# A change to a kernel

A Trainium2 kernel in raw Bass. Each change is traced through the code before it is run; then its result is given, and at the end why.

## The inputs

The reference program's inputs, by name, type and shape:

~~~text
L0_attn_x: float32 [8, 1024, 256]
L0_attn_W1: float32 [256, 1024]
L0_attn_b1: float32 [1024]
L0_attn_W2: float32 [256, 256]
L0_attn_b2: float32 [256]
L0_attn_gamma: float32 [256]
L0_attn_beta: float32 [256]
L0_ffn_ln1_g: float32 [256]
L0_ffn_ln1_b: float32 [256]
L0_ffn_w1: float32 [1024, 256]
L0_ffn_b1: float32 [1024]
L0_ffn_ln2_g: float32 [1024]
L0_ffn_ln2_b: float32 [1024]
L0_ffn_w2: float32 [256, 1024]
L0_ffn_b2: float32 [256]
~~~

## The kernel

This version passes the check below.

~~~python
import numpy as np
import concourse.bass as bass
from concourse import mybir
from contextlib import ExitStack
F32 = mybir.dt.float32
F32R = mybir.dt.float32r
BF16 = mybir.dt.bfloat16
ALU = mybir.AluOpType
ACT = mybir.ActivationFunctionType
P = 128
NB, SEQ, D = 8, 1024, 256
HEADS, DH = 16, 16
HID = 1024
EPS = 1e-5
DC = D // P
HC = HID // P
T = SEQ // P
HPC = P // DH
HALF = 512
NH = SEQ // HALF
PAIR = 2 * P
NP = T // 2
PARTS = 3
QROWS = PARTS * DH
KROWS = (PARTS + 2) * DH
GROUPS = DC * NH * 2 * T
PHASE = GROUPS // DC
RUN = 2 * T
ROUND = 1.5 * 2.0 ** 23
SLOTS = {g: [] for g in range(GROUPS)}
def put(slot, kind, *args):
    SLOTS[slot].append((kind, *args))
put(0, "zt", 0), put(0, "zt", 1), put(1, "a", 0), put(2, "zt", 2), put(2, "zt", 3)
put(3, "vs", 1), put(3, "a", 1), put(4, "a", 2), put(5, "a", 3)
put(6, "k", 1, 0), put(7, "q", 1, 0), put(7, "u", 0, 0), put(8, "k", 1, 1), put(8, "u", 0, 1), put(9, "q", 1, 1)
put(10, "u", 1, 0), put(11, "u", 1, 1)
put(9, "hn", 0), put(10, "h", 0), put(11, "hn", 1), put(11, "px")
for _n in range(4):
    put(12 + _n // 2, "f1", _n // 2, _n % 2)
put(14, "h", 1)
GELU = [15, 24, 33, 42]
for _i, s in enumerate(GELU):
    put(s, "gelu", _i)
    if _i < NP - 1:
        for _n in range(4):
            put(s + _n // 2, "f1", 2 * _i + 2 + _n // 2, _n % 2)
    put(s + 1, "ln2", _i), put(s + 3, "nrm2", _i)
    if _i < NP - 2:
        put(s + 6, "hn", _i + 2), put(s + 7, "h", _i + 2)
    if _i != NP - 2:
        put(s + 4, "g", 2 * _i, 0), put(s + 5, "g", 2 * _i, 1), put(s + 7, "f2", 2 * _i)
        put(s + 7, "g", 2 * _i + 1, 0), put(s + 8, "g", 2 * _i + 1, 1), put(s + 9, "f2", 2 * _i + 1)
    else:
        put(s + 5, "g", 2 * _i, 0), put(s + 6, "g", 2 * _i, 1), put(s + 8, "f2", 2 * _i)
        put(s + 9, "g", 2 * _i + 1, 0), put(s + 9, "g", 2 * _i + 1, 1), put(s + 10, "f2", 2 * _i + 1)
put(40, "ln1"), put(50, "xn", 0)
for _i in range(NP):
    if _i < NP - 1:
        put(51 + _i, "xn", _i + 1)
    put(51 + _i, "xt", _i)
put(53, "k", 0, 0), put(54, "q", 0, 0), put(55, "k", 0, 1), put(56, "q", 0, 1)
for _i, s in enumerate((58, 59, 61, 62)):
    put(s, "v", _i)
put(63, "vs", 0)
POST = ("zt", "a")
def is_next(s):
    return s[0] in ("ln1", "xn", "xt", "v") or s[0] in ("k", "q") and s[1] == 0
FILLERS = ("zt", "a", "u", "h", "f1", "g", "f2", "xt", "k", "q", "v")
ORDER = [s for g in range(GROUPS) for s in SLOTS[g]]
PIECES = [s for s in ORDER if s[0] in FILLERS]
POS = {s: n for n, s in enumerate(PIECES)}
NPOST = sum(s[0] in POST for s in PIECES)
NNEXT = sum(is_next(s) for s in PIECES)
NPIECES = len(PIECES)
assert NPIECES % 2 == 0 and NPOST % 2 == 0 and NNEXT % 2 == 0
assert all(POS[s] < NPOST for s in PIECES if s[0] in POST)
assert all(POS[s] >= NPIECES - NNEXT for s in PIECES if is_next(s))
def bank_of(step):
    return POS[step] % 2
def turn_of(body, step):
    n = POS[step] // 2 + 1
    if isinstance(body, int) and body < 0:
        return n - (NPIECES - NNEXT) // 2
    base = body * (NPIECES // 2) + (NNEXT - NPOST) // 2
    if isinstance(body, int) and body == NB:
        base = base - NNEXT // 2
    return base + n
def hybrid_block_kernel(nc, x, W1, b1, b1c, W2, b2, gamc, betc, l1gc, l1bc, w1T, fb1, l2gc, l2bc, w2T, fb2, out):
    xv = x.rearrange("b (p t) d -> b p t d", p=P)
    ov = out.rearrange("b (p t) d -> b p t d", p=P)
    kd = [nc.dram_tensor(f"k_scratch{c}", [HPC, KROWS, SEQ], BF16, kind="Internal").ap() for c in range(DC)]
    qd = [nc.dram_tensor(f"q_scratch{c}", [HPC, QROWS, SEQ], BF16, kind="Internal").ap() for c in range(DC)]
    ctx = ExitStack()
    with ctx:
        top = [nc.sbuf_base + (-nc.sbuf_base) % 64]
        def at(name, shape, dt, offset):
            return nc.alloc_sbuf_tensor_at(name, shape, dt, offset=offset)
        def sb(name, shape, dt):
            offset = top[0]
            size = int(np.prod(shape[1:])) * (2 if dt == BF16 else 4)
            top[0] = offset + size + (-size) % 32
            return at(name, shape, dt, offset)
        QS = sb("QS", [P, HEADS, SEQ], BF16)
        KS = sb("KS", [P, HEADS, SEQ], BF16)
        V = sb("V", [P, T, HEADS // 2, 3 * DH], F32)
        uz_at = top[0]
        uz = sb("uz", [P, DC, SEQ], F32)
        attn_at = top[0]
        attn = sb("attn", [P, 2, 4, HALF], F32)
        W1h = sb("W1h", [P, DC, 4 * D], F32R)
        W1l = sb("W1l", [P, DC, 4 * D], F32R)
        Wq1 = sb("Wq1", [P, DC, HID], F32R)
        Wq2 = sb("Wq2", [P, HC, D], F32R)
        W2c = sb("W2c", [P, DC, D], F32)
        vraw = sb("vraw", [P, T, D], F32)
        xh_at = top[0]
        xh = sb("xh", [P, DC, SEQ], F32R)
        xl = sb("xl", [P, DC, SEQ], F32R)
        hid = at("hid", [P, 4, HID], F32, xh_at)
        hT_at = top[0]
        hTh = sb("hTh", [P, DC, PAIR], F32R)
        hTl = sb("hTl", [P, DC, PAIR], F32R)
        hgh = sb("hgh", [P, 2, HALF], F32R)
        hgl = sb("hgl", [P, 2, HALF], F32R)
        part_at = top[0]
        part = sb("part", [P, T, D], F32)
        xin = sb("xin", [P, T, D], F32)
        fb1b = sb("fb1b", [P, HID], F32)
        kst = sb("kst", [P, PARTS, HALF], BF16)
        qst = sb("qst", [P, PARTS, HALF], BF16)
        qkf = sb("qkf", [P, HALF], F32)
        normed = sb("normed", [P, 2, D], F32)
        tmp = sb("tmp", [P, HALF], F32)
        bvb = sb("bvb", [P, D], F32)
        cst = sb("cst", [P, D], F32)
        ident = sb("ident", [P, P], F32)
        b1s = sb("b1s", [P, 4 * DC], F32)
        gam = sb("gam", [P, DC], F32)
        bet = sb("bet", [P, DC], F32)
        l1g = sb("l1g", [P, DC], F32)
        l1b = sb("l1b", [P, DC], F32)
        l2g = sb("l2g", [P, HC], F32)
        l2b = sb("l2b", [P, HC], F32)
        epst = sb("epst", [P, 2 * T], F32)
        mhalf = sb("mhalf", [P, 2 * T], F32)
        st1 = sb("st1", [P, T, 6], F32)
        mv1 = sb("mv1", [P, T, 2], F32)
        rp1 = sb("rp1", [P, 2 * T], F32)
        rs1 = sb("rs1", [P, 2 * T], F32)
        st2 = sb("st2", [P, 2, 2, 6], F32)
        mv2 = sb("mv2", [P, 2, 2], F32)
        rp2 = sb("rp2", [P, 2], F32)
        rs2 = sb("rs2", [P, 2], F32)
        st3 = sb("st3", [P, 2, 6], F32)
        mv3 = sb("mv3", [P, T, 2], F32)
        rp3 = sb("rp3", [P, 2], F32)
        rs3 = sb("rs3", [P, T], F32)
        asum = sb("asum", [P, 2], F32)
        cm = sb("cm", [P, 2], F32)
        scl = sb("scl", [P, 2], F32)
        cq = sb("cq", [P, 2], F32)
        w1raw = at("w1raw", [P, DC, 4 * D], F32, attn_at)
        wfraw = at("wfraw", [P, DC, HID], F32, attn_at + 4 * DC * 4 * D)
        wsraw = at("wsraw", [P, HC, D], F32, hT_at)
        w2raw = at("w2raw", [P, DC * D], F32, hT_at + 4 * HC * D)
        b2b = at("b2b", [P, D], F32, hT_at + 4 * (HC + DC) * D)
        fb2b = at("fb2b", [P, D], F32, hT_at + 4 * (HC + DC + 1) * D)
        bcasts = at("bcasts", [P, DC + HC, P], F32, uz_at)
        ones = at("ones", [P, P], F32, uz_at + 4 * (DC + HC) * P)
        onesm = at("onesm", [P, P], F32, uz_at + 4 * (DC + HC + 1) * P)
        junk = at("junk", [P, HC * D], F32, part_at)
        w2g = tmp
        SP = ctx.enter_context(nc.psum_tensor("scores", [P, 4, HALF], F32))
        OP = ctx.enter_context(nc.psum_tensor("outs", [P, 2, HALF], F32))
        FP = ctx.enter_context(nc.psum_tensor("fill", [P, 2, HALF], F32))
        def sem(name):
            return ctx.enter_context(nc.semaphore(name))
        s_w1 = sem("w1_loaded")
        s_w1s = sem("w1_split")
        s_b1 = sem("projection_biases_loaded")
        s_wf = sem("wf_loaded")
        s_ws = sem("ws_loaded")
        s_vec = sem("vectors_loaded")
        s_abs = sem("abs_summed")
        s_tot = sem("abs_total")
        s_ident = sem("identity_made")
        s_const = sem("pool_constants")
        s_ones = sem("ones_made")
        s_bc = sem("setup_operands")
        s_cmm = sem("setup_products")
        s_setup = sem("setup_done")
        s_x = sem("x_loaded")
        s_norm = sem("normed_pair")
        s_mv1, s_rs1 = sem("input_moments"), sem("input_rstd")
        s_mv2, s_rs2 = sem("hidden_moments"), sem("hidden_rstd")
        s_mv3, s_rs3 = sem("z_moments"), sem("z_rstd")
        s_fill = [sem("filled0"), sem("filled1")]
        s_evac = [sem("evacuated0"), sem("evacuated1")]
        s_xh = sem("x_high_part")
        s_split = sem("qk_split")
        s_kw = sem("k_parts_written")
        s_qw = sem("q_parts_written")
        s_stack = [sem("stacked0"), sem("stacked1")]
        s_v = sem("v_ready")
        s_score = sem("scores_ready")
        s_silu = sem("attn_ready")
        s_av = sem("av_done")
        s_z = sem("z_ready")
        s_ht = sem("h_split")
        s_gelu = sem("gelu_done")
        s_hn = sem("hidden_normed")
        s_hg = sem("hidden_split")
        s_out = sem("out_written")
        block = ctx.enter_context(nc.Block())
        def wait_filled(eng, b, step):
            eng.wait_ge(s_fill[bank_of(step)], turn_of(b, step))
        def wait_evacuated(eng, b, step):
            eng.wait_ge(s_evac[bank_of(step)], turn_of(b, step))
        def steps(g, first, last):
            for s in SLOTS[g]:
                if first and s[0] in POST or last and (is_next(s) or s == ("vs", 0)):
                    continue
                yield s
        PRO = [s for s in ORDER if is_next(s) or s == ("vs", 0)]
        EPI = [s for s in ORDER if s[0] in POST]
        @block.sync
        def _(sp):
            def load_x(b):
                sp.dma_start(xin[:, :, :], xv[b, :, :, :]).then_inc(s_x, 16)
            def write_parts(b, c):
                if c == 0:
                    sp.wait_ge(s_stack[0], 96 * b)
                    sp.wait_ge(s_stack[1], 96 * b)
                for h in range(NH):
                    cols = slice(h * HALF, (h + 1) * HALF)
                    n = 2 * (NH * c + h)
                    sp.wait_ge(s_split, 8 * b + n + 1)
                    for r in range(PARTS + 2):
                        sp.dma_start(kd[c][:, r * DH:(r + 1) * DH, cols], kst[:, r % PARTS, :]).then_inc(s_kw, 16)
                    sp.wait_ge(s_split, 8 * b + n + 2)
                    for r in range(PARTS):
                        sp.dma_start(qd[c][:, r * DH:(r + 1) * DH, cols], qst[:, r, :]).then_inc(s_qw, 16)
            def load_stack(b, c, reused):
                sp.wait_ge(s_kw, 320 * b + 160 * (c + 1))
                sp.wait_ge(s_qw, 192 * b + 96 * (c + 1))
                if reused:
                    sp.wait_ge(s_score, 2 * GROUPS * (b - 1) + 2 * PHASE * (c + 1))
                heads = slice(c * HPC, (c + 1) * HPC)
                for i, first in enumerate((1, 2, 0)):
                    rows = QROWS if i < 2 else P - 2 * QROWS
                    dst = slice(i * QROWS, i * QROWS + rows)
                    sp.dma_start(KS[dst, heads, :],
                                 kd[c][:, first * DH:first * DH + rows, :].rearrange("h r n -> r h n")).then_inc(s_stack[c], 16)
                    sp.dma_start(QS[dst, heads, :],
                                 qd[c][:, 0:rows, :].rearrange("h r n -> r h n")).then_inc(s_stack[c], 16)
            def store(b):
                for i in range(2):
                    wait_evacuated(sp, b + 1, ("a", 2 * i + 1))
                    ts = slice(i * T // 2, (i + 1) * T // 2)
                    sp.dma_start(ov[b, :, ts, :], part[:, ts, :]).then_inc(s_out, 16)
            def body(b, first=False, last=False):
                if not first:
                    store(b - 1)
                write_parts(b, 1)
                load_stack(b, 1, not first)
                if not last:
                    sp.wait_ge(s_norm, NP + 2 * NP * b + NP)
                    load_x(b + 1)
                    write_parts(b + 1, 0)
                    load_stack(b + 1, 0, True)
            load_x(0)
            sp.dma_start(w1raw[:, :, :], W1.rearrange("(c p) n -> p c n", p=P)).then_inc(s_w1, 16)
            sp.dma_start(b1s[:, :], b1c).then_inc(s_b1, 16)
            sp.dma_start(bvb[:, :], b1[D:2 * D].partition_broadcast(P)).then_inc(s_b1, 16)
            sp.dma_start(wfraw[:, :, :], w1T.rearrange("(c p) n -> p c n", p=P)).then_inc(s_wf, 16)
            sp.dma_start(wsraw[:, :, :], w2T.rearrange("(c p) n -> p c n", p=P)).then_inc(s_ws, 16)
            sp.dma_start(w2raw[:, :].rearrange("p (c n) -> p c n", c=DC), W2.rearrange("(c p) n -> p c n", p=P)).then_inc(s_vec, 16)
            for dst, src in ((gam, gamc), (bet, betc), (l1g, l1gc), (l1b, l1bc), (l2g, l2gc), (l2b, l2bc)):
                sp.dma_start(dst[:, :], src).then_inc(s_vec, 16)
            for dst, src in ((fb1b, fb1), (b2b, b2), (fb2b, fb2)):
                sp.dma_start(dst[:, :], src.partition_broadcast(P)).then_inc(s_vec, 16)
            write_parts(0, 0)
            load_stack(0, 0, False)
            body(0, first=True)
            with sp.Fori(1, NB - 1) as b:
                body(b)
            body(NB - 1, last=True)
            store(NB - 1)
            sp.wait_ge(s_out, 32 * NB)
        @block.gpsimd
        def _(pool):
            nc.gpsimd.memset(ident[:, :], 0.0)
            nc.gpsimd.memset(epst[:, :], EPS).then_inc(s_const, 1)
            nc.gpsimd.memset(mhalf[:, :], -0.5).then_inc(s_const, 1)
            pool.drain()
            nc.gpsimd.affine_select(out=ident[:, :], in_=ident[:, :], compare_op=ALU.not_equal, fill=1.0,
                                    base=0, pattern=[[-1, P]], channel_multiplier=1).then_inc(s_ident, 1)
            def rsqrt(out_ap, in_ap, tmp_ap, n, done):
                nc.gpsimd.tensor_tensor(tmp_ap, in_ap, epst[:, 0:n], ALU.add)
                pool.drain()
                nc.gpsimd.tensor_tensor(out_ap, tmp_ap, mhalf[:, 0:n], ALU.pow).then_inc(done, 1)
            def input_rstd(b):
                pool.wait_ge(s_mv1, b + 1)
                nc.gpsimd.tensor_tensor(rp1[:, 0:T], mv1[:, :, 1], epst[:, 0:T], ALU.add)
                pool.drain()
                nc.gpsimd.tensor_tensor(rp1[:, T:2 * T], rp1[:, 0:T], epst[:, 0:T], ALU.mult)
                pool.drain()
                nc.gpsimd.tensor_tensor(rp1[:, T:2 * T], rp1[:, T:2 * T], mv1[:, :, 1], ALU.add)
                pool.drain()
                nc.gpsimd.tensor_tensor(rs1[:, :], rp1[:, :], mhalf[:, :], ALU.pow).then_inc(s_rs1, 1)
            def step(b, kind, *a):
                if kind in ("zt", "ln2", "ln1"):
                    pool.drain()
                if kind == "zt":
                    pool.wait_ge(s_mv3, NP * (b - 1) + a[0] + 1)
                    rsqrt(rs3[:, 2 * a[0]:2 * a[0] + 2], mv3[:, 2 * a[0]:2 * a[0] + 2, 1], rp3[:, :], 2, s_rs3)
                elif kind == "ln2":
                    pool.wait_ge(s_mv2, NP * b + a[0] + 1)
                    rsqrt(rs2[:, :], mv2[:, :, 1], rp2[:, :], 2, s_rs2)
                elif kind == "ln1":
                    input_rstd(b + 1)
            def body(b, first=False, last=False):
                for g in range(GROUPS):
                    for s in steps(g, first, last):
                        step(b, *s)
            pool.wait_ge(s_const, 2)
            step(-1, "ln1")
            nc.gpsimd.memset(V[:, :, :, :], 0.0).then_inc(s_const, 1)
            body(0, first=True)
            with pool.Fori(1, NB - 1) as b:
                body(b)
            body(NB - 1, last=True)
            for s in EPI:
                step(NB, *s)
        @block.scalar
        def _(act):
            def silu_group(b, g, first):
                for hf in range(2):
                    act.wait_ge(s_score, 2 * GROUPS * b + 2 * g + hf + 1)
                    if hf == 0 and not (first and g < 2):
                        act.wait_ge(s_av, GROUPS * b + g - 1)
                    nc.scalar.activation(attn[:, g % 2, 2 * hf:2 * hf + 2, :], SP[:, 2 * hf:2 * hf + 2, :],
                                         ACT.Silu).then_inc(s_silu, 1)
            def project(b, step, out_ap, col):
                wait_filled(act, b, step)
                k = bank_of(step)
                nc.scalar.activation(out_ap, FP[:, k, :], ACT.Silu, bias=b1s[:, col:col + 1]).then_inc(s_evac[k], 1)
            def place_v(b, c, reused):
                wait_evacuated(act, b - 1, ("v", NP - 1))
                if reused:
                    act.wait_ge(s_av, GROUPS * (b - 1) + PHASE * (c + 1))
                pairs = slice(c * HPC // 2, (c + 1) * HPC // 2)
                src = vraw[:, :, c * P:(c + 1) * P].rearrange("p t (j o d) -> p t j o d", o=2, d=DH)
                for o in range(2):
                    ins = nc.scalar.activation(V[:, :, pairs, 2 * o * DH:2 * o * DH + DH], src[:, :, :, o, :], ACT.Silu)
                ins.then_inc(s_v, 1)
            def step(b, first, kind, *a):
                me = (kind, *a)
                if kind == "xt":
                    wait_filled(act, b, me)
                    k, i = bank_of(me), a[0]
                    nc.scalar.activation(xh[:, :, i * PAIR:(i + 1) * PAIR],
                                         FP[:, k, :].rearrange("p (c n) -> p c n", c=DC), ACT.Copy).then_inc(s_xh, 1)
                elif kind in ("k", "q"):
                    c, h = a
                    n = 2 * (NH * c + h) + (kind == "q")
                    act.wait_ge(s_split, 8 * (b + 1 - c) + n)
                    project(b, me, qkf[:, :], (3 if kind == "k" else 2) * DC + c)
                elif kind == "u":
                    c, h = a
                    project(b, me, uz[:, c, h * HALF:(h + 1) * HALF], c)
                elif kind == "vs":
                    place_v(b if a[0] else b + 1, a[0], not (first and a[0] == 1))
                elif kind == "gelu":
                    i = a[0]
                    wait_evacuated(act, b, ("f1", 2 * i + 1, 1))
                    rows = hid[:, 2 * i % 4:2 * i % 4 + 2, :]
                    nc.scalar.activation(rows, rows, ACT.Gelu).then_inc(s_gelu, 1)
            def body(b, first=False, last=False):
                for g in range(GROUPS):
                    silu_group(b, g, first)
                    for s in steps(g, first, last):
                        step(b, first, *s)
            nc.scalar.preload_act_table(ACT.Silu)
            act.wait_ge(s_b1, 32)
            for s in PRO:
                if s[0] == "vs":
                    act.wait_ge(s_const, 3)
                    place_v(0, 0, False)
                else:
                    step(-1, True, *s)
            for i, (w, s) in enumerate(((wfraw, s_wf), (wsraw, s_ws))):
                act.wait_ge(s, 16)
                if i:
                    act.wait_ge(s_abs, i)
                nc.scalar.activation(junk[:, :], w[:, :, :].rearrange("p c n -> p (c n)"), ACT.Abs,
                                     accum_out=asum[:, i:i + 1]).then_inc(s_abs, 1)
            act.wait_ge(s_setup, 1)
            body(0, first=True)
            with act.Fori(1, NB - 1) as b:
                body(b)
            body(NB - 1, last=True)
        @block.vector
        def _(dve):
            V_ = nc.vector
            def split_w1():
                dve.wait_ge(s_w1, 16)
                V_.tensor_copy(W1h[:, :, :], w1raw[:, :, :])
                dve.drain()
                V_.tensor_tensor(W1l[:, :, :], w1raw[:, :, :], W1h[:, :, :].bitcast(F32), ALU.subtract).then_inc(s_w1s, 1)
            def setup():
                dve.drain()
                V_.memset(ones[:, :], 1.0).then_inc(s_ones, 1)
                V_.memset(onesm[:, :], 1.0 / D)
                dve.wait_ge(s_vec, 16 * 10)
                for c in range(DC):
                    cols = slice(c * D, (c + 1) * D)
                    V_.tensor_scalar(w2g[:, cols], w2raw[:, cols], gam[:, c:c + 1], None, ALU.mult)
                dve.wait_ge(s_ones, 1)
                for n in range(DC + HC):
                    v = bet[:, n:n + 1] if n < DC else l2b[:, n - DC:n - DC + 1]
                    ins = V_.tensor_scalar(bcasts[:, n, :], ones[:, :], v, None, ALU.mult)
                ins.then_inc(s_bc, 1)
                dve.wait_ge(s_tot, 1)
                V_.tensor_scalar(cm[:, :], OP[:, 0, D:D + 2], 1.0 / (D * HID), 1e-5, ALU.mult, ALU.max)
                dve.drain()
                V_.reciprocal(scl[:, :], cm[:, :])
                dve.drain()
                V_.reciprocal(cq[:, :], scl[:, :])
                for i, (raw, q) in enumerate(((wfraw, Wq1), (wsraw, Wq2))):
                    V_.tensor_scalar(raw[:, :, :], raw[:, :, :], scl[:, i:i + 1], 1.0, ALU.mult, ALU.min)
                    dve.drain()
                    V_.tensor_scalar(raw[:, :, :], raw[:, :, :], -1.0, ROUND, ALU.max, ALU.add)
                    dve.drain()
                    ins = V_.tensor_scalar(q[:, :, :], raw[:, :, :], ROUND, None, ALU.subtract)
                    ins.then_inc(s_bc, 1)
                dve.wait_ge(s_cmm, 1)
                for c in range(DC):
                    V_.tensor_tensor(W2c[:, c, :], w2g[:, c * D:(c + 1) * D], OP[:, 0, 0:D], ALU.subtract)
                V_.tensor_tensor(cst[:, :], OP[:, 1, 0:D], b2b[:, :], ALU.add)
                V_.scalar_tensor_tensor(out=junk[:, 0:D], in0=OP[:, 1, D:2 * D], scalar=cq[:, 1:2], in1=fb2b[:, :],
                                        op0=ALU.mult, op1=ALU.add)
                dve.drain()
                V_.tensor_tensor(cst[:, :], cst[:, :], junk[:, 0:D], ALU.add).then_inc(s_setup, 1)
            def stats(rows, st, mv, done):
                for j, views in enumerate(rows):
                    for n, v in enumerate(views):
                        V_.bn_stats(st[:, j, n, :] if len(views) > 1 else st[:, j, :], v)
                dve.drain()
                for j, views in enumerate(rows):
                    src = st[:, j, :, :].rearrange("p a b -> p (a b)") if len(views) > 1 else st[:, j, :]
                    ins = V_.bn_aggr(mv[:, j, :], src)
                ins.then_inc(done, 1)
            def norm_pair(b, i, col, after):
                if after is not None:
                    wait_filled(dve, *after)
                for j in range(2):
                    t = 2 * i + j
                    ins = V_.tensor_scalar(normed[:, j, :], xin[:, t, :], mv1[:, t, 0:1], rs1[:, col + t:col + t + 1],
                                           ALU.subtract, ALU.mult)
                ins.then_inc(s_norm, 1)
            def output(b, o):
                c, h = o // NH, o % NH
                dve.wait_ge(s_av, GROUPS * b + RUN * (o + 1))
                wait_evacuated(dve, b, ("u", c, h))
                z = uz[:, c, h * HALF:(h + 1) * HALF]
                V_.scalar_tensor_tensor(out=z, in0=OP[:, o % 2, :], scalar=1.0 / SEQ, in1=z,
                                        op0=ALU.mult, op1=ALU.mult).then_inc(s_z, 1)
            def step(b, kind, *a):
                dve.drain()
                me = (kind, *a)
                k = bank_of(me) if me in POS else None
                if kind == "zt":
                    i = a[0]
                    wait_filled(dve, b, me)
                    for j in range(2):
                        ins = V_.bn_stats(st3[:, j, :], FP[:, k, j * D:(j + 1) * D])
                    ins.then_inc(s_evac[k], 1)
                    dve.drain()
                    for j in range(2):
                        ins = V_.bn_aggr(mv3[:, 2 * i + j, :], st3[:, j, :])
                    ins.then_inc(s_mv3, 1)
                elif kind == "a":
                    i = a[0]
                    wait_filled(dve, b, me)
                    dve.wait_ge(s_rs3, NP * (b - 1) + i + 1)
                    for j in range(2):
                        t = 2 * i + j
                        ins = V_.scalar_tensor_tensor(out=part[:, t, :], in0=FP[:, k, j * D:(j + 1) * D],
                                                      scalar=rs3[:, t:t + 1], in1=part[:, t, :],
                                                      op0=ALU.mult, op1=ALU.add)
                    ins.then_inc(s_evac[k], 1)
                elif kind == "px":
                    dve.wait_ge(s_out, 32 * b)
                    V_.tensor_tensor(part[:, :, :], xin[:, :, :],
                                     cst[:, :].unsqueeze(1).broadcast_to([P, T, D]), ALU.add)
                elif kind == "hn":
                    i = a[0]
                    norm_pair(b, i, T, (b - 1, ("xt", NP - 1)) if i == 0 else (b, ("h", i - 1)))
                elif kind == "h":
                    wait_filled(dve, b, me)
                    y = tmp[:, :].rearrange("p (c n) -> p c n", c=DC)
                    for c in range(DC):
                        ins = V_.tensor_scalar(y[:, c, :], FP[:, k, c * PAIR:(c + 1) * PAIR],
                                               l1g[:, c:c + 1], l1b[:, c:c + 1], ALU.mult, ALU.add)
                    ins.then_inc(s_evac[k], 1)
                    dve.drain()
                    V_.tensor_copy(hTh[:, :, :], y)
                    dve.drain()
                    V_.tensor_tensor(hTl[:, :, :], y, hTh[:, :, :].bitcast(F32), ALU.subtract).then_inc(s_ht, 1)
                elif kind == "f1":
                    t, hf = a
                    wait_filled(dve, b, me)
                    cols = slice(hf * HALF, (hf + 1) * HALF)
                    V_.scalar_tensor_tensor(out=hid[:, t % 4, cols], in0=FP[:, k, :], scalar=cq[:, 0:1],
                                            in1=fb1b[:, cols], op0=ALU.mult, op1=ALU.add).then_inc(s_evac[k], 1)
                elif kind == "ln2":
                    i = a[0]
                    dve.wait_ge(s_gelu, NP * b + i + 1)
                    stats([[hid[:, (2 * i + j) % 4, n * HALF:(n + 1) * HALF] for n in range(2)] for j in range(2)],
                          st2, mv2, s_mv2)
                elif kind == "nrm2":
                    i = a[0]
                    dve.wait_ge(s_rs2, NP * b + i + 1)
                    for j in range(2):
                        row = hid[:, (2 * i + j) % 4, :]
                        ins = V_.tensor_scalar(row, row, mv2[:, j, 0:1], rs2[:, j:j + 1], ALU.subtract, ALU.mult)
                    ins.then_inc(s_hn, 1)
                elif kind == "g":
                    t, r = a
                    wait_filled(dve, b, me)
                    V_.tensor_tensor(tmp[:, :].rearrange("p (c n) -> p c n", n=P),
                                     FP[:, k, :].rearrange("p (c n) -> p c n", n=P),
                                     l2g[:, 4 * r:4 * r + 4].unsqueeze(2).broadcast_to([P, 4, P]),
                                     ALU.mult).then_inc(s_evac[k], 1)
                    dve.drain()
                    V_.tensor_copy(hgh[:, r, :], tmp[:, :])
                    dve.drain()
                    V_.tensor_tensor(hgl[:, r, :], tmp[:, :], hgh[:, r, :].bitcast(F32), ALU.subtract).then_inc(s_hg, 1)
                elif kind == "f2":
                    t = a[0]
                    wait_filled(dve, b, me)
                    V_.scalar_tensor_tensor(out=part[:, t, :], in0=FP[:, k, 0:D], scalar=cq[:, 1:2],
                                            in1=part[:, t, :], op0=ALU.mult, op1=ALU.add).then_inc(s_evac[k], 1)
                elif kind == "ln1":
                    dve.wait_ge(s_x, 16 * (b + 2))
                    stats([[xin[:, t, :]] for t in range(T)], st1, mv1, s_mv1)
                elif kind == "xn":
                    i = a[0]
                    if i == 0:
                        dve.wait_ge(s_rs1, b + 2)
                    prologue = isinstance(b, int) and b < 0
                    norm_pair(b, i, 0, (b, ("xt", i - 1)) if i else None if prologue else (b, ("h", NP - 1)))
                elif kind == "xt":
                    i = a[0]
                    dve.wait_ge(s_xh, NP * (b + 1) + i + 1)
                    cols = slice(i * PAIR, (i + 1) * PAIR)
                    V_.tensor_tensor(xl[:, :, cols], FP[:, k, :].rearrange("p (c n) -> p c n", c=DC),
                                     xh[:, :, cols].bitcast(F32), ALU.subtract).then_inc(s_evac[k], 1)
                elif kind in ("k", "q"):
                    c, h = a
                    dst, wrote, each = (kst, s_kw, 80) if kind == "k" else (qst, s_qw, 48)
                    wait_evacuated(dve, b, me)
                    dve.wait_ge(wrote, each * (4 * (b + 1 - c) + NH * c + h))
                    V_.tensor_copy(dst[:, 0, :], qkf[:, :])
                    dve.drain()
                    V_.tensor_tensor(qkf[:, :], qkf[:, :], dst[:, 0, :], ALU.subtract)
                    dve.drain()
                    V_.tensor_copy(dst[:, 1, :], qkf[:, :])
                    dve.drain()
                    V_.tensor_tensor(dst[:, 2, :], qkf[:, :], dst[:, 1, :], ALU.subtract).then_inc(s_split, 1)
                elif kind == "v":
                    i = a[0]
                    wait_filled(dve, b, me)
                    if i == 0:
                        dve.wait_ge(s_v, 2 * (b + 1))
                    V_.tensor_tensor(vraw[:, 2 * i:2 * i + 2, :], FP[:, k, :].rearrange("p (t n) -> p t n", t=2),
                                     bvb[:, :].unsqueeze(1).broadcast_to([P, 2, D]), ALU.add).then_inc(s_evac[k], 1)
            def body(b, first=False, last=False):
                for g in range(GROUPS):
                    for s in steps(g, first, last):
                        step(b, *s)
                    if g == 0 and not first:
                        output(b - 1, DC * NH - 1)
                    if g and g % RUN == 0:
                        output(b, g // RUN - 1)
            step(-1, "ln1")
            split_w1()
            dve.wait_ge(s_b1, 32)
            for s in PRO:
                if s != ("ln1",):
                    step(-1, *s)
            setup()
            body(0, first=True)
            with dve.Fori(1, NB - 1) as b:
                body(b)
            body(NB - 1, last=True)
            output(NB - 1, DC * NH - 1)
            for s in EPI:
                step(NB, *s)
        @block.tensor
        def _(pe):
            mm = nc.tensor.matmul
            def where(g):
                return g // PHASE, g // RUN % NH, g // T % 2, g % T
            def scores(b, g, first):
                c, h, o, t = where(g)
                if g % PHASE == 0:
                    pe.wait_ge(s_stack[c], 96 * (b + 1))
                for j in range(4):
                    if j % 2 == 0 and not (first and g == 0):
                        pe.wait_ge(s_silu, 2 * GROUPS * b + 2 * g + j // 2 - 1)
                    head = c * HPC + 2 * j + o
                    ins = mm(SP[:, j, :], KS[:, head, t * P:(t + 1) * P], QS[:, head, h * HALF:(h + 1) * HALF],
                             start=True, stop=True)
                    if j % 2:
                        ins.then_inc(s_score, 1)
            def times_v(b, g, first):
                c, h, o, t = where(g)
                if g % PHASE == 0:
                    pe.wait_ge(s_v, 2 * b + c + 1)
                if g % RUN == 0 and not (first and g < 2 * RUN):
                    pe.wait_ge(s_z, DC * NH * b + g // RUN - 1)
                pe.wait_ge(s_silu, 2 * GROUPS * b + 2 * g + 2)
                for j in range(4):
                    ins = mm(OP[32 * j:32 * j + 32, g // RUN % 2, :], V[:, t, c * HPC // 2 + j, o * DH:o * DH + 2 * DH],
                             attn[:, g % 2, j, :], start=(o == 0 and t == 0), stop=(o == 1 and t == T - 1))
                ins.then_inc(s_av, 1)
            def weights(w, kc, col):
                return w[:, kc, col:col + P]
            def step(b, kind, *a):
                me = (kind, *a)
                if me not in POS:
                    return
                k = bank_of(me)
                bank = FP[:, k, :]
                if not (isinstance(b, int) and turn_of(b, me) <= 1):
                    pe.wait_ge(s_evac[k], turn_of(b, me) - 1)
                if kind in ("xt", "h"):
                    i = a[0]
                    pe.wait_ge(s_norm, (NP + 2 * NP * b + i + 1) if kind == "h" else (2 * NP * (b + 1) + i + 1))
                    for c in range(DC):
                        for j in range(2):
                            ins = nc.tensor.transpose(bank[:, c * PAIR + j * P:c * PAIR + (j + 1) * P],
                                                      normed[:, j, c * P:(c + 1) * P], ident[:, :])
                elif kind in ("k", "q", "u"):
                    c, h = a
                    wait_evacuated(pe, b if is_next(me) else b - 1, ("xt", 2 * h + 1))
                    col = {"u": 0, "q": 2 * D, "k": 3 * D}[kind] + c * P
                    cols = slice(h * HALF, (h + 1) * HALF)
                    passes = [(w, r, kc) for kc in range(DC) for w, r in ((W1h, xh), (W1h, xl), (W1l, xh))]
                    for n, (w, r, kc) in enumerate(passes):
                        ins = mm(bank, w[:, kc, col:col + P], r[:, kc, cols], start=n == 0, stop=n == len(passes) - 1)
                elif kind == "v":
                    i = a[0]
                    wait_evacuated(pe, b, ("xt", i))
                    passes = [(w, r, kc) for kc in range(DC) for w, r in ((W1h, xh), (W1h, xl), (W1l, xh))]
                    for j in range(2):
                        toks = slice((2 * i + j) * P, (2 * i + j + 1) * P)
                        for n, (w, r, kc) in enumerate(passes):
                            ins = mm(bank[:, j * D:(j + 1) * D], r[:, kc, toks], w[:, kc, D:2 * D],
                                     start=n == 0, stop=n == len(passes) - 1)
                elif kind == "f1":
                    t, hf = a
                    pe.wait_ge(s_ht, NP * b + t // 2 + 1)
                    passes = [(r, kc) for kc in range(DC) for r in (hTh, hTl)]
                    for n, (r, kc) in enumerate(passes):
                        ins = mm(bank, r[:, kc, t % 2 * P:(t % 2 + 1) * P], Wq1[:, kc, hf * HALF:(hf + 1) * HALF],
                                 start=n == 0, stop=n == len(passes) - 1)
                elif kind == "g":
                    t, r = a
                    pe.wait_ge(s_hn, NP * b + t // 2 + 1)
                    for n in range(4):
                        col = (4 * r + n) * P
                        ins = nc.tensor.transpose(bank[:, n * P:(n + 1) * P], hid[:, t % 4, col:col + P], ident[:, :])
                elif kind == "f2":
                    t = a[0]
                    passes = [(w, r, n) for r in range(2) for n in range(4) for w in (hgh, hgl)]
                    for i, (w, r, n) in enumerate(passes):
                        if i % 8 == 0:
                            pe.wait_ge(s_hg, 2 * T * b + 2 * t + r + 1)
                        ins = mm(bank[:, 0:D], w[:, r, n * P:(n + 1) * P], Wq2[:, 4 * r + n, :],
                                 start=i == 0, stop=i == len(passes) - 1)
                elif kind == "zt":
                    i = a[0]
                    pe.wait_ge(s_z, DC * NH * b - (i < NP // 2))
                    for j in range(2):
                        for c in range(DC):
                            toks = slice((2 * i + j) * P, (2 * i + j + 1) * P)
                            ins = nc.tensor.transpose(bank[:, j * D + c * P:j * D + (c + 1) * P], uz[:, c, toks], ident[:, :])
                elif kind == "a":
                    i = a[0]
                    for j in range(2):
                        toks = slice((2 * i + j) * P, (2 * i + j + 1) * P)
                        for c in range(DC):
                            ins = mm(bank[:, j * D:(j + 1) * D], uz[:, c, toks], W2c[:, c, :], start=c == 0, stop=c == DC - 1)
                ins.then_inc(s_fill[k], 1)
            def body(b, first=False, last=False):
                for g in range(GROUPS):
                    scores(b, g, first)
                    if g == 0 and not first:
                        times_v(b - 1, GROUPS - 1, False)
                    for s in steps(g, first, last):
                        step(b, *s)
                    if g:
                        times_v(b, g - 1, first)
            pe.wait_ge(s_ident, 1)
            for s in PRO:
                if s == ("k", 0, 0):
                    pe.wait_ge(s_w1s, 1)
                step(-1, *s)
            pe.wait_ge(s_abs, 2)
            pe.wait_ge(s_ones, 1)
            mm(OP[:, 0, D:D + 2], ones[:, :], asum[:, :], start=True, stop=True).then_inc(s_tot, 1)
            pe.wait_ge(s_bc, 3)
            for c in range(DC):
                mm(OP[:, 0, 0:D], onesm[:, :], w2g[:, c * D:(c + 1) * D], start=c == 0, stop=c == DC - 1)
            for c in range(DC):
                mm(OP[:, 1, 0:D], bcasts[:, c, :], w2raw[:, c * D:(c + 1) * D], start=c == 0, stop=c == DC - 1)
            for c in range(HC):
                ins = mm(OP[:, 1, D:2 * D], bcasts[:, DC + c, :], Wq2[:, c, :].bitcast(F32), start=c == 0, stop=c == HC - 1)
            ins.then_inc(s_cmm, 1)
            pe.wait_ge(s_setup, 1)
            body(0, first=True)
            with pe.Fori(1, NB - 1) as b:
                body(b)
            body(NB - 1, last=True)
            times_v(NB - 1, GROUPS - 1, False)
            for s in EPI:
                step(NB, *s)
def kernel(L0_attn_x, L0_attn_W1, L0_attn_b1, L0_attn_W2, L0_attn_b2, L0_attn_gamma, L0_attn_beta,
           L0_ffn_ln1_g, L0_ffn_ln1_b, L0_ffn_w1, L0_ffn_b1, L0_ffn_ln2_g, L0_ffn_ln2_b, L0_ffn_w2, L0_ffn_b2):
    import numpy as _np
    import concourse.bacc as _bacc
    from concourse import mybir as _mybir
    from concourse.bass_utils import run_bass_kernel_spmd as _run
    def columns(v):
        return _np.ascontiguousarray(_np.asarray(v).reshape(-1, P).T)
    arrays = {
        "x": _np.ascontiguousarray(L0_attn_x),
        "W1": _np.ascontiguousarray(L0_attn_W1),
        "b1": _np.ascontiguousarray(L0_attn_b1),
        "b1c": columns(L0_attn_b1),
        "W2": _np.ascontiguousarray(L0_attn_W2),
        "b2": _np.ascontiguousarray(L0_attn_b2),
        "gamc": columns(L0_attn_gamma),
        "betc": columns(L0_attn_beta),
        "l1gc": columns(L0_ffn_ln1_g),
        "l1bc": columns(L0_ffn_ln1_b),
        "w1T": _np.ascontiguousarray(_np.asarray(L0_ffn_w1).T),
        "fb1": _np.ascontiguousarray(L0_ffn_b1),
        "l2gc": columns(L0_ffn_ln2_g),
        "l2bc": columns(L0_ffn_ln2_b),
        "w2T": _np.ascontiguousarray(_np.asarray(L0_ffn_w2).T),
        "fb2": _np.ascontiguousarray(L0_ffn_b2),
    }
    nc = _bacc.Bacc("TRN2", target_bir_lowering=False, num_devices=1)
    args = [nc.dram_tensor(f"in_{n}", a.shape, _mybir.dt.from_np(a.dtype), kind="ExternalInput").ap()
            for n, a in arrays.items()]
    out = nc.dram_tensor("out_dram", (NB, SEQ, D), _mybir.dt.float32, kind="ExternalOutput").ap()
    hybrid_block_kernel(nc, *args, out)
    r = _run(nc, [{f"in_{n}": a for n, a in arrays.items()}], core_ids=[0])
    return r.results[0]["out_dram"]
~~~

## The check

Each version is built for the chip and then run in the instruction-level simulator with its race detector on. The run must end, and the outputs must be finite and agree with the reference within bounds. A version can fail by a data race, a semaphore race, a deadlock, NaN or inf, wrong values, a read of memory that it has not written, or a refusal by the build. The simulator fills memory that was never written with NaN and refuses most reads of bytes that still belong to an earlier tile.

## Change 1, to the kernel above

~~~diff
--- before.py
+++ after.py
@@ -381,6 +381,13 @@
                     silu_group(b, g, first)
                     for s in steps(g, first, last):
                         step(b, first, *s)
+            def sum_of_abs(i):
+                w, loaded = ((wfraw, s_wf), (wsraw, s_ws))[i]
+                act.wait_ge(loaded, 16)
+                if i:
+                    act.wait_ge(s_abs, i)
+                nc.scalar.activation(junk[:, :], w[:, :, :].rearrange("p c n -> p (c n)"), ACT.Abs,
+                                     accum_out=asum[:, i:i + 1]).then_inc(s_abs, 1)
             nc.scalar.preload_act_table(ACT.Silu)
             act.wait_ge(s_b1, 32)
             for s in PRO:
@@ -389,13 +396,9 @@
                     place_v(0, 0, False)
                 else:
                     step(-1, True, *s)
-            for i, (w, s) in enumerate(((wfraw, s_wf), (wsraw, s_ws))):
-                act.wait_ge(s, 16)
-                if i:
-                    act.wait_ge(s_abs, i)
-                nc.scalar.activation(junk[:, :], w[:, :, :].rearrange("p c n -> p (c n)"), ACT.Abs,
-                                     accum_out=asum[:, i:i + 1]).then_inc(s_abs, 1)
-            act.wait_ge(s_setup, 1)
+                if s[0] == "q":
+                    sum_of_abs(s[2])
+            act.wait_ge(s_bc, 2)
             body(0, first=True)
             with act.Fori(1, NB - 1) as b:
                 body(b)
@@ -408,8 +411,7 @@
                 V_.tensor_copy(W1h[:, :, :], w1raw[:, :, :])
                 dve.drain()
                 V_.tensor_tensor(W1l[:, :, :], w1raw[:, :, :], W1h[:, :, :].bitcast(F32), ALU.subtract).then_inc(s_w1s, 1)
-            def setup():
-                dve.drain()
+            def setup_broadcasts():
                 V_.memset(ones[:, :], 1.0).then_inc(s_ones, 1)
                 V_.memset(onesm[:, :], 1.0 / D)
                 dve.wait_ge(s_vec, 16 * 10)
@@ -421,19 +423,21 @@
                     v = bet[:, n:n + 1] if n < DC else l2b[:, n - DC:n - DC + 1]
                     ins = V_.tensor_scalar(bcasts[:, n, :], ones[:, :], v, None, ALU.mult)
                 ins.then_inc(s_bc, 1)
+            def setup_scales():
                 dve.wait_ge(s_tot, 1)
                 V_.tensor_scalar(cm[:, :], OP[:, 0, D:D + 2], 1.0 / (D * HID), 1e-5, ALU.mult, ALU.max)
                 dve.drain()
                 V_.reciprocal(scl[:, :], cm[:, :])
                 dve.drain()
                 V_.reciprocal(cq[:, :], scl[:, :])
-                for i, (raw, q) in enumerate(((wfraw, Wq1), (wsraw, Wq2))):
-                    V_.tensor_scalar(raw[:, :, :], raw[:, :, :], scl[:, i:i + 1], 1.0, ALU.mult, ALU.min)
-                    dve.drain()
-                    V_.tensor_scalar(raw[:, :, :], raw[:, :, :], -1.0, ROUND, ALU.max, ALU.add)
-                    dve.drain()
-                    ins = V_.tensor_scalar(q[:, :, :], raw[:, :, :], ROUND, None, ALU.subtract)
-                    ins.then_inc(s_bc, 1)
+            def setup_ternary(raw, q, scale):
+                dve.drain()
+                V_.tensor_scalar(raw[:, :, :], raw[:, :, :], scale, 1.0, ALU.mult, ALU.min)
+                dve.drain()
+                V_.tensor_scalar(raw[:, :, :], raw[:, :, :], -1.0, ROUND, ALU.max, ALU.add)
+                dve.drain()
+                V_.tensor_scalar(q[:, :, :], raw[:, :, :], ROUND, None, ALU.subtract).then_inc(s_bc, 1)
+            def setup_constants():
                 dve.wait_ge(s_cmm, 1)
                 for c in range(DC):
                     V_.tensor_tensor(W2c[:, c, :], w2g[:, c * D:(c + 1) * D], OP[:, 0, 0:D], ALU.subtract)
@@ -590,7 +594,14 @@
             for s in PRO:
                 if s != ("ln1",):
                     step(-1, *s)
-            setup()
+                if s == ("q", 0, 1):
+                    setup_broadcasts()
+                elif s == ("v", 1):
+                    setup_scales()
+                    setup_ternary(wfraw, Wq1, scl[:, 0:1])
+                elif s == ("v", NP - 1):
+                    setup_ternary(wsraw, Wq2, scl[:, 1:2])
+            setup_constants()
             body(0, first=True)
             with dve.Fori(1, NB - 1) as b:
                 body(b)
@@ -617,6 +628,8 @@
                         ins.then_inc(s_score, 1)
             def times_v(b, g, first):
                 c, h, o, t = where(g)
+                if first and g == 0:
+                    pe.wait_ge(s_setup, 1)
                 if g % PHASE == 0:
                     pe.wait_ge(s_v, 2 * b + c + 1)
                 if g % RUN == 0 and not (first and g < 2 * RUN):
@@ -708,19 +721,20 @@
             for s in PRO:
                 if s == ("k", 0, 0):
                     pe.wait_ge(s_w1s, 1)
+                if s == ("v", 0):
+                    pe.wait_ge(s_abs, 2)
+                    pe.wait_ge(s_ones, 1)
+                    mm(OP[:, 0, D:D + 2], ones[:, :], asum[:, :], start=True, stop=True).then_inc(s_tot, 1)
                 step(-1, *s)
-            pe.wait_ge(s_abs, 2)
-            pe.wait_ge(s_ones, 1)
-            mm(OP[:, 0, D:D + 2], ones[:, :], asum[:, :], start=True, stop=True).then_inc(s_tot, 1)
-            pe.wait_ge(s_bc, 3)
+            pe.wait_ge(s_bc, 1)
             for c in range(DC):
                 mm(OP[:, 0, 0:D], onesm[:, :], w2g[:, c * D:(c + 1) * D], start=c == 0, stop=c == DC - 1)
             for c in range(DC):
                 mm(OP[:, 1, 0:D], bcasts[:, c, :], w2raw[:, c * D:(c + 1) * D], start=c == 0, stop=c == DC - 1)
+            pe.wait_ge(s_bc, 3)
             for c in range(HC):
                 ins = mm(OP[:, 1, D:2 * D], bcasts[:, DC + c, :], Wq2[:, c, :].bitcast(F32), start=c == 0, stop=c == HC - 1)
             ins.then_inc(s_cmm, 1)
-            pe.wait_ge(s_setup, 1)
             body(0, first=True)
             with pe.Fori(1, NB - 1) as b:
                 body(b)
~~~

### Trace

1. The diff in order.
- ACT gains `sum_of_abs(i)` (wfraw/wsraw, junk, asum, s_abs). It is called after q(0,0) and q(0,1) in the prologue.
- ACT's `wait_ge(s_setup, 1)` becomes `wait_ge(s_bc, 2)`.
- DVE's `setup` is cut into broadcasts (after q(0,1)), scales and the Wq1 ternary (after v1), the Wq2 ternary (after v3), and constants at the end. The leading drain goes, and each ternary gains one.
- PE's `times_v` at the first g=0 gains `wait_ge(s_setup, 1)`, and the wait before `body(0)` goes.
- PE's asum product into `OP[:, 0, D:D+2]` moves before v0.
- PE's first constant products wait for s_bc 1, with the 3 only before the Wq2 product.

2. Prologue order. PRO is ln1, xn0, xn1, xt0, xn2, xt1, xn3, xt2, k00, xt3, q00, k01, q01, v0, v1, v2, v3, vs0, with slots 53 and 54 settled by put order: the xn/xt loop runs before the k/q puts, so slot 53 is xn3, xt2, k00 and slot 54 is xt3, q00. NNEXT = 4+2+2+4 = 12, and NPIECES-NNEXT is even, so v0 and v2 take FP bank 0, v1 and v3 bank 1. The triggers ("q",0,1), ("v",1), ("v",3) all exist in PRO, and `s[2]` of the two q steps is 0 and 1.

3. Can the new waits deadlock? PE before v0 needs s_abs 2 (ACT after q01, whose loads sp issued before `write_parts`) and s_ones (DVE after q01). Both need only q01, which PE has already filled. DVE after v1 waits for s_tot, issued by PE before v0. DVE's broadcasts need s_vec 160: w2raw, six vectors and three broadcasts make ten loads, all issued early. PE then needs s_bc 3, which DVE gives after v3; DVE then needs s_cmm, and PE's times_v(0) needs s_setup. ACT needs s_bc 2 only. No cycle appears.

4. Semaphore values. s_bc rises 1, 2, 3 from DVE alone. s_abs rises 1, 2 from ACT alone, with the second sum waiting for 1, so junk's two writes stay ordered. No wait can be met by two different increments.

5. Does ACT write attn too early? attn is 16384 bytes: w1raw covers 0..8191 and wfraw 8192..16383. The Wq1 ternary is the last reader of wfraw and carries s_bc 2; split_w1 read w1raw earlier on DVE, with drains between. `act.wait_ge(s_bc, 2)` closes both halves. wsraw is not under attn.

6. Does ACT write uz while PE reads bcasts? uz's first 6144 bytes hold bcasts, ones and onesm. ACT first writes uz at u(0,0), after `wait_filled`. PE fills that step after all constant products, and the Trainium skill says MATMULs start and complete in program order. DVE's own uses of ones end before s_bc 1. Closed.

7. Other overlays. junk is part: DVE's `junk[:, 0:D]` write follows s_cmm, which follows PE's wait for s_abs 2; px comes later on DVE. wsraw, w2raw, b2b and fb2b lie under hTh..hgl; the first write there is DVE's h(0), after `setup_constants`, which waited for s_cmm. tmp as w2g is written after q01; the v steps do not touch tmp, and h(0) comes after s_cmm. The in-place ternaries follow s_tot, hence both Abs reads.

8. Is s_bc 1 enough for PE's operands? onesm, w2g and bcasts are written by DVE before the instruction that carries s_bc 1. The next Vector operation starts only when the pipe empties, so the last one's completion covers the earlier ones. w2raw was waited for through s_vec by DVE. Wq2 is read only after s_bc 3. scl and cq get drains before each use.

9. Now OP bank 0. The writers are PE's `mm(OP[:, 0, D:D + 2], ...)` before v0 and `mm(OP[:, 0, 0:D], onesm...)` after v3. The reader between is DVE's `V_.tensor_scalar(cm[:, :], OP[:, 0, D:D + 2], ...)`, after v1. Each bank is 512 fp32, so columns 0..255 and 256..257 share bank 0 on all four quadrants. Does anything order the cm read before the later matmul?

10. The old line was `pe.wait_ge(s_bc, 3)`, and both ternary increments came after the cm read. The new line is `pe.wait_ge(s_bc, 1)`, and that increment is in `setup_broadcasts`, before v0 and the cm read. The other waits on PE's path: v2 waits for bank 0's evacuation by v0; v3 waits for bank 1's evacuation by v1. Both increments precede `setup_scales` in DVE's order. v3 does not wait for v2's evacuation, which would lie after the cm read. s_norm, s_abs and s_ones are older. So no semaphore orders the read before the write.

11. Do the bytes overlap? No: 256..257 against 0..255. `start=True` clears bits of the bank, not data, so cm's values would stand. The hazard is the bank: the Trainium skill says a TensorE write and a VectorE read on one bank and quadrant collide even at disjoint columns, and that guards must be by bank. On a typical schedule cm is read directly after v1 while PE still has v3's 12 products to do, so an actual overlap in time is unlikely; the fault is the missing order.

12. The remaining OP uses. OP bank 1 is read only after s_cmm. The first times_v writes OP bank 0 after s_setup, which follows DVE's last OP read. scores uses SP and fillers use FP, so dropping the earlier s_setup wait on PE is harmless. Wq1 and Wq2 reach PE through s_bc 3 before any f1 or f2; W2c and cst are covered by s_setup and DVE's drains.

13. Weighing. Attn, uz, junk and the counts are closed. The one open point is the unordered pair on OP bank 0: DVE's cm read and PE's first constant product, left by weakening 3 to 1. A detector that works by bank and by ordering reports it in the prologue; one that compares bytes, or needs simultaneous access, would let it through with right values. The forecast is a data race by PSUM bank, with real doubt.

Verdict before the run: it fails with a data race (chance of passing: 42 in 100).

### Result

The version failed with a data race.

~~~text
PsumBankConflict: PSUM bank conflict (core 0): PE WRITE(outs) and the earlier DVE READ(outs) both use PSUM bank 4, partitions 0-31, and nothing orders them: the earlier instruction is DVE instruction #63 and engine PE is only synchronized with DVE instructions through #62.
Prior Instruction I-2297 : DVE TensorScalarPtr wait:S[abs_total]>=1 out=[dt.float32@cm_100_set:[[2, 128], [1, 2]]] in=[dt.float32@outs_set+256:[[1024, 128], [1, 2]], 0.000003814697265625, 0.00001] op0=AluOpType.mult reverse0=False op1=AluOpType.max reverse1=False apply_transpose=False is_tensor_scalar_addr=False is_scalar_tensor_tensor=False is_tensor_tensor_scan=False negate_second_output=False 
Current Instruction I-3995 :  PE Matmult wait:S[setup_operands]>=1 out=[dt.float32@outs_set:[[1024, 128], [1, 256]]] in=[dt.float32@tmp_74_set:[[512, 128], [1, 256]], dt.float32@onesm_111_set:[[128, 128], [1, 128]]] start_tensor_calc=True stop_tensor_calc=False tile_size=(128, 128) tile_position=(0, 0) 
~~~

## Trying a fix

Steps 9 to 11 already found this fault. The write is PE's `onesm` by `w2g` product, waiting for `setup_operands` 1; DVE #63 is the `cm` read at `outs`+256, bank 4. The broadcasts' increment orders PE only through #62; the Wq1 ternary's increment 2 follows the read.

~~~diff
--- before.py
+++ after.py
@@ -727,5 +727,5 @@
                     mm(OP[:, 0, D:D + 2], ones[:, :], asum[:, :], start=True, stop=True).then_inc(s_tot, 1)
                 step(-1, *s)
-            pe.wait_ge(s_bc, 1)
+            pe.wait_ge(s_bc, 2)
             for c in range(DC):
                 mm(OP[:, 0, 0:D], onesm[:, :], w2g[:, c * D:(c + 1) * D], start=c == 0, stop=c == DC - 1)
~~~

Increment 2 comes from the last instruction of the Wq1 ternary, behind drains that follow the `cm` read, so both constant products are ordered after it. DVE reaches that increment with only `s_tot`, which PE raises before v0, so no cycle forms. Increment 3 follows increment 2 across drains, so the count is sound. The remaining risk is a fault in the other moved setup work that the first report hid; the overlays traced again look closed. Chance of passing: 92 in 100.

The patched version passed the check.

The run confirms that waiting for `s_bc` 2 clears the report and that no other fault shows; the patched version was not run on a chip. It cures the fault, giving up the overlap of the first two constant products with the Wq1 ternary. Two readings need correcting. "orders PE only through #62": `s_bc` 1 comes before v0; v3's wait for v1's evacuation likely gives #62. "with only `s_tot`": DVE also waits for the fills of v0 and v1.

## Why change 1 failed

The deciding rule is the Trainium skill's on PSUM: guard by bank and quadrant, since a TensorE write and a VectorE read collide even at disjoint columns. Before the change, `pe.wait_ge(s_bc, 3)` stood ahead of the product, and increments 2 and 3 both followed the read. A chip raises an error only if the two overlap in time. v3's 12 products stand between, so harm is possible but unlikely (not run).

The trace in hindsight. The forecast was right. Step 10 decided it, and step 11 chose the bank rule over the byte ranges; the run settled the doubt in step 13 about a detector that "compares bytes".

Step 8 is false in "starts only when the pipe empties". The Trainium skill says an instruction that is not held starts earlier, and that the DRAIN is not a data-visibility fence. So the reason given there for `onesm`, `w2g` and `bcasts` does not support its conclusion that the last completion covers the earlier ones. The conclusion itself was not refuted, since the reported pair does not involve it. The patched version no longer rests on it: `s_bc` 2 comes after explicit `dve.drain()` calls that follow those writes.

To carry over. When a wait on a counting semaphore is lowered so that products start earlier, list which reads and writes on the other engine the old count also covered, and compare PSUM operands by bank and quadrant, not by columns.
